# A change to a kernel

A Trainium2 kernel in raw Bass. Each change is traced through the code before it is run; then its result is given, and at the end why.

## The inputs

The reference program's inputs, by name, type and shape:

~~~text
L0_attn_x: float32 [2, 2048, 256]
L0_attn_Wq: float32 [2, 128, 256]
L0_attn_Wk: float32 [128, 256]
L0_attn_Wv: float32 [128, 256]
L0_attn_Wo: float32 [256, 256]
L0_ffn_Wg: float32 [256, 8]
L0_ffn_bg: float32 [8]
L0_ffn_Wt: float32 [256, 1]
L0_ffn_bt: float32 [1]
L0_ffn_W1: float32 [8, 256, 1024]
L0_ffn_b1: float32 [8, 1024]
L0_ffn_W2: float32 [8, 1024, 256]
L0_ffn_b2: float32 [8, 256]
L0_c: float32 [2, 256]
L0_wmod: float32 [256, 1536]
~~~

## The kernel

This version passes the check below. Parts that the changes do not touch are left out, as marked.

~~~python
from contextlib import ExitStack
import concourse.bass as bass
from concourse import mybir
F32 = mybir.dt.float32
F32R = mybir.dt.float32r
ALU = mybir.AluOpType
ACT = mybir.ActivationFunctionType
AX_X = mybir.AxisListType.X
P = 128
B, T, D = 2, 2048, 256
HS, NH = 128, 2
E, FF = 8, 1024
# ... lines 13 to 23 left out
HUGE = 3.0e38
# ... lines 25 to 35 left out
AHEAD, BEHIND = 4, 2
XS, PBUF, SUM_SLOTS = 8, 2, 4
# ... lines 38 to 41 left out
EARLY = 2 * SPLIT_FROM
# ... lines 43 to 76 left out
def chunks_of(i):
    return TIME[i] // 4 + 1
def width_of(i, chunk):
    return min(512, (TIME[i] + 1) * P - chunk * 512)
def stages_by_kind():
# ... lines 82 to 93 left out
    for k in ("S", "M"):
        kinds[k] = [(k, i, 4 * h + c) for i in range(TILES) for h in range(NH) for c in range(chunks_of(i))]
    kinds["N"] = [("N", i, h) for i in range(TILES) for h in range(NH) if chunks_of(i) > 1]
# ... lines 97 to 100 left out
STAGES = stages_by_kind()
AT = {stage: n + 1 for stages in STAGES.values() for n, stage in enumerate(stages)}
TOTAL = {kind: len(stages) for kind, stages in STAGES.items()}
# ... lines 104 to 115 left out
def parts_of(stage):
    kind, i, g = stage
    if stage in LATE:
        return []
    free_keys = [("PV", LAST_OLD, groups_of(LAST_OLD) - 1, "PE"), ("bT", POS[0, GT - 1], 0, "ACT")]
    if kind == "traw":
        return [("ACT", 600, free_keys), ("POOL", 1350, [("traw", i, 0, "ACT")])]
    if kind == "tsum":
        return [("DVE", 700, free_keys + [("tsum", i - 1, 0, "DVE")]), ("ACT", 600, [("tsum", i, 0, "DVE")])]
    if kind == "tlo":
        return [("DVE", 700, [("tsum", i, 0, "ACT"), ("tsum", min(i + 1, 3), 0, "DVE")])]
# ... lines 127 to 133 stand in the diff
        after = [("silu", 0, 0, "DVE"), ("wmod", late, 0, "SP")]
        if PRE_AFTER[i] is not None:
            after.append(("qkv", PRE_AFTER[i], 0, "PE"))
        return [("PE", 3600 if i == 2 else 1900, after),
                ("ACT", 600, [("pre", i, 0, "PE")]) if what == "gates" else ("DVE", 900, [("pre", i, 0, "PE")])]
    if kind == "wq":
        return [("ACT", 1250, [("wqkv", 0, 0, "SP")]), ("DVE", 1150, [("wq", 0, 0, "ACT")])]
# ... lines 141 to 143 left out
    if kind == "norm":
        n = ok(i + AHEAD) + ok(i - BEHIND)
        after = [("rstd", i - 2, 0, "POOL"), ("xa", i - 2 + AHEAD, 0, "DVE"), ("xb", i - 2 - BEHIND, 0, "ACT"),
                 ("Y", i - BEHIND, 0, "DVE"), ("x", i + AHEAD, 0, "SP")]
        if i + AHEAD >= XS:
            after.append(("Y", i + AHEAD - XS, 0, "DVE", 2600))
        return [("DVE", 600 * n + 60, after), ("POOL", 200, [("norm", i, 0, "DVE")]),
# ... lines 151 to 153 left out
    if kind == "xa":
        if i < XA_DVE:
            return [("DVE", 1450, [("rstd", i - AHEAD, 0, "POOL"), ("aT", i - 2, 0, "PE"), ("pre", 0, 0, "DVE")])]
        return [("DVE", 420, [("rstd", i - AHEAD, 0, "POOL"), ("aT", i - 2, 0, "PE")]),
                ("POOL", 1560, [("xa", i, 0, "DVE"), ("pre", PRE.index(("rows", BATCH[i])), 0, "DVE")])]
    if kind == "xb":
        return [("ACT", 480, [("rstd", i + BEHIND, 0, "POOL"), ("bT", i - 2, 0, "PE"), ("Y", i, 0, "DVE")])]
    if kind == "aT":
        return [("PE", 218, [("xa", i, 0, "DVE" if i < XA_DVE else "POOL"), ("qkv", i - 1, 0, "PE")]),
                ("ACT", 390, [("aT", i, 0, "PE"), ("qkv", i - 1, 0, "PE")]),
                ("DVE", 425, [("aT", i, 0, "ACT")])]
    if kind == "bT":
        return [("PE", 218, [("xb", i, 0, "ACT")]),
                ("ACT", 940, [("bT", i, 0, "PE"), ("pre", 2, 0, "DVE")])]
    if kind == "qkv":
        started = [("wo", B - 1, 2, "DVE")] if i == POS[1, 0] else []
        parts = [("PE", 1390, [("aT", i, 0, "DVE"), ("wq", 0, 0, "DVE")]),
                 ("ACT", 770, [("qkv", i, 0, "PE"), ("rope", i - 1, 0, "POOL")] + started)]
        return parts + [("DVE", 280, [("qkv", i, 0, "ACT")])] if TIME[i] >= EARLY else parts
    if kind == "rope":
        return [("POOL", 3300, [("qkv", i, 0, "ACT"), ("rotT", i - 1, 0, "PE"), ("cos", 0, 0, "SP")])]
    if kind == "rotT":
        was = [("S", i - QS, 4 + chunks_of(i - QS) - 1, "PE")] if i >= QS else []
        first = [("pre", len(PRE) - 1, 0, "PE")] if i == POS[1, 0] else []
        return [("PE", 330, [("rope", i, 0, "POOL")] + first), ("ACT", 680, [("rotT", i, 0, "PE")] + was),
                ("DVE", 750, [("rotT", i, 0, "ACT")])]
    if kind == "S":
        chunk = g % 4
        after = [("rotT", i, 0, "DVE")]
# ... lines 183 to 189 stand in the diff
            after.append(("T", i - PBUF, groups_of(i - PBUF) - 1, "PE"))
        return [("DVE", 230 + 1.05 * width_of(i, g % 4), after)]
    if kind == "N":
        return [("DVE", 200, [("M", i, 4 * g + chunks_of(i) - 1, "DVE")])]
    if kind == "E":
        after = [("N", i, g, "DVE") if chunks_of(i) > 1 else ("M", i, 4 * g, "DVE")]
        return [("ACT", 480 + 0.83 * P * (TIME[i] + 1), after + [("Y", i - SUM_SLOTS, 0, "DVE")])]
    if kind == "T":
        n, before = len(blocks_of(i, g)), PT_BEFORE[stage]
        after = [("PV", *before[1:], "PE")] if before else []
        parts = [("PE", 218 * n, [("E", i, 1, "ACT")]), ("ACT", 180 + 212 * n, [("T", i, g, "PE")] + after)]
        return parts + [("DVE", 150 + 269 * n, [("T", i, g, "ACT")])] if is_split(g) else parts
    if kind == "PV":
        after = [("T", i, g, "DVE" if is_split(g) else "ACT")]
        if g == 0:
            after += [("O", i - 1, 0, "DVE"), ("qkv", i, 0, "DVE" if TIME[i] >= EARLY else "ACT")]
        return [("PE", (353 if is_split(g) else 430) * len(blocks_of(i, g)), after)]
    if kind == "O":
        return [("ACT", 390, [("PV", i, groups_of(i) - 1, "PE"), ("Y", i - 1, 0, "PE")]),
                ("DVE", 425, [("O", i, 0, "ACT")])]
    if kind == "Y":
        return [("PE", 710, [("O", i, 0, "DVE"), ("wo", BATCH[i], 1, "DVE")]),
                ("DVE", 1300, [("Y", i, 0, "PE"), ("xb", i - 2, 0, "ACT")])]
    if kind == "gate":
        return [("PE", 1900, [("bT", QUARTER_ENDS[QUARTER_ORDER[i]], 0, "ACT")]), ("DVE", 230, [("gate", i, 0, "PE")])]
# ... lines 215 to 217 left out
PATIENCE = {
    "PE": {"aT": 853, "bT": 900, "qkv": 1076, "rotT": 985, "Y": 940, "pre": 1334, "gate": 1978, "S": 975,
# ... lines 220 to 222 left out
    "DVE": {"xa": -3943, "aT": -1508, "qkv": -1657, "rotT": -6407, "O": -1114, "Y": -1222, "norm": 94,
            "pre": -1071, "wq": 1020, "wo": 225, "G1": -3210, "G2": -3508, "gate": -4620, "tsum": 821,
            "tlo": -79, "M": -3080, "N": -1556, "T": -671},
    "POOL": {"xa": 1625, "rope": 2132, "norm": 1836, "rstd": 2160, "traw": 352, "split": -1582},
}
PASS_ON = {"PE": 260, "ACT": 120, "DVE": 120, "POOL": 130, "SP": 0}
# ... lines 229 to 239 left out
def order_stages(patience):
    queues, free, orders = {}, {}, {}
    ends = dict(LOADED)
    for stages in STAGES.values():
        for stage in stages:
            for engine, length, after in parts_of(stage):
                queues.setdefault((engine, stage[0]), []).append(
                    (stage, length, [x for x in after if x[:3] in AT or x[:4] in LOADED]))
                free[engine], orders[engine] = 0.0, []
    heads = {q: 0 for q in queues}
    last_in = {"T": [None] * T_BANKS, "M": [None] * M_BANKS}
    turn = {"T": 0, "M": 0}
    data_ready = {}
    while heads:
        best = None
        for (engine, kind), n in heads.items():
            stage, length, after = queues[engine, kind][n]
            if (engine, kind, n) not in data_ready:
                if any(x[:4] not in ends for x in after):
                    continue
                data_ready[engine, kind, n] = max(
                    [0.0] + [ends[x[:4]] + (PASS_ON[x[3]] if x[3] != engine else 70 * (engine != "PE"))
                             + (x[4] if len(x) > 4 else 0) for x in after])
            start = max(free[engine], data_ready[engine, kind, n])
            banks = None
            if engine == "PE":
                banks = "T" if kind in T_READER else "M" if kind in M_READER or kind == "pre" else None
# ... lines 267 to 275 left out
        _, engine, kind, stage, start, length, banks = best
# ... lines 277 to 286 left out
def idle_fill():
    fill, free = {}, 1000.0
    for stage in ORDER["PE"]:
        length = next(n for engine, n, _ in parts_of(stage) if engine == "PE")
        gap = ENDS[(*stage, "PE")] - length - free
        free = ENDS[(*stage, "PE")]
# ... lines 293 to 297 left out
def turns(kinds, banks):
    bank, before, last = {}, {}, [None] * banks
    for n, stage in enumerate(stage for stage in ORDER["PE"] if stage[0] in kinds):
# ... lines 301 to 305 left out
def adaln_block(nc, x, wqkvT, woT, wgt, bgt, w1, b1, w2, b2, c, wmod, cos, sin, ident, mask, out):
# ... lines 307 to 311 left out
    with outer:
        def sem(name):
            return outer.enter_context(nc.semaphore(name))
        def keep(name, shape, dt=F32):
            return outer.enter_context(nc.sbuf_tensor(name, shape, dt))
        banks = [outer.enter_context(nc.psum_tensor(f"bank{i}", [P, 512], F32)) for i in range(8)]
        h2f = keep("h2f", [P, B, PAIRS, KD, 2 * UTOK])
        ident_sb = keep("ident_sb", [P, P])
# ... lines 320 to 342 left out
        def keys_of(b, sb):
            return (sb(f"k{b}_hi", [P, T], F32R), sb(f"k{b}_lo", [P, T], F32R), sb(f"v{b}", [P, EARLY, HS]),
                    sb(f"v{b}_hi", [P, NT - EARLY, HS], F32R), sb(f"v{b}_lo", [P, NT - EARLY, HS], F32R))
# ... lines 346 to 351 left out
            keep("rest0", [P, KEYS_MORE])
        with ExitStack() as first:
            sb = with_(first)
            cos_sb, sin_sb = sb("cos_sb", [P, NT, HS // 2]), sb("sin_sb", [P, NT, HS // 2])
            rows = sb("rows", [P, B, 2, D])
            xa = sb("xa", [P, 2, D])
            hT_hi, hT_lo = sb("hT_hi", [P, KD * P], F32R), sb("hT_lo", [P, KD * P], F32R)
# ... lines 359 to 366 stand in the diff
        for _ in range(2):
            weight_slot()
        with ExitStack() as first:
            probs = [with_(first)(f"probs{i}", [P, NH, T]) for i in range(PBUF)]
        wqkv_raw = probs[1][:, 0, 0:KD * QKV].rearrange("p (k n) -> p k n", k=KD)
        h_hi, h_lo = keep("h_hi", [P, RING, UTOK], F32R), keep("h_lo", [P, RING, UTOK], F32R)
        g_sb = keep("g_sb", [P, 2, UTOK])
        p1_u3, u2 = keep("p1_u3", [P, UTOK]), keep("u2", [P, UTOK])
        c_sb = keep("c_sb", [P, 2, UTOK])
        with ExitStack() as first:
            sb = with_(first)
            wmod_raw = sb("wmod_raw", [P, KD, 6 * D])
            s_rows = sb("s_rows", [P, KD, B, P])
            wo_size = sb("wo_size", [P, 2 * D])
            wo_raw = sb("wo_raw", [P, NH, D])
            attn_gates = sb("attn_gates", [P, B, D])
# ... lines 383 to 389 left out
        k_hi, k_lo, v_sb, v_hi, v_lo = zip(keys0, keys1)
        with ExitStack() as first:
            sb = with_(first)
            pT = sb("pT", [P, WHOLE_SLOTS, 512])
            pT_hi, pT_lo = sb("pT_hi", [P, SPLIT_SLOTS, 512], F32R), sb("pT_lo", [P, SPLIT_SLOTS, 512], F32R)
            q_hi, q_lo = sb("q_hi", [P, QS, NH * P], F32R), sb("q_lo", [P, QS, NH * P], F32R)
            wo_hi, wo_lo = sb("wo_hi", [P, B, NH, D], F32R), sb("wo_lo", [P, B, NH, D], F32R)
            x_sb = sb("x_sb", [P, XS, D])
            x1_sb, y0_sb = sb("x1_sb", [P, 2, D]), sb("y0_sb", [P, D])
            xb = sb("xb", [P, 2, D])
            o_hi, o_lo = sb("o_hi", [P, NH * P], F32R), sb("o_lo", [P, NH * P], F32R)
            wgt_sb, bgt_sb, logits = sb("wgt_sb", [P, KD, GATE_WIDE * NG]), sb("bgt_sb", [P, NG]), sb("logits", [P, TILES, NG])
            weights = sb("weights", [P, NT, E])
            exp_z, row_a, row_b, thr_a, thr_b = (sb(n, [P, NT]) for n in ("exp_z", "row_a", "row_b", "thr_a", "thr_b"))
            c_cols = sb("c_cols", [P, KD, B])
            c_exp, c_sig, c_rec, s_cols = (sb(n, [P, KD, B]) for n in ("c_exp", "c_sig", "c_rec", "s_cols"))
            mod_cols = sb("mod_cols", [P, B, 2, KD])
            top, neg = sb("top", [P, 2, NH, 4]), sb("neg", [P, 2, NH])
            sums, rsums = sb("sums", [P, SUM_SLOTS, NH]), sb("rsums", [P, NH])
            stats, mv = sb("stats", [P, 2, 2, 6]), sb("mv", [P, 2, 2, 2])
            var_eps, ln_v, rs0, rs1, rs2, rs3, rstd = (sb(n, [P, 2, 2]) for n in (
                "var_eps", "ln_v", "rs0", "rs1", "rs2", "rs3", "rstd"))
            scaled_mean, less_mean = sb("scaled_mean", [P, 2]), sb("less_mean", [P, 2])
# ... lines 413 to 420 left out
        (l_ident, l_c, l_wmod, l_wqkv, l_wo, l_cos, l_sin, l_mask, l_wgt, l_bgt, l_b1, l_wgates, l_wrows) = s_ld
        s_x = [sem(f"s_x{i}") for i in range(XS)]
        s_st = [sem(f"s_st{i}") for i in range(2)]
        s_pre_d, act_c, dve_idle = sem("s_pre_d"), sem("act_c"), sem("dve_idle")
        pe_pre, dve_pre, act_pre = sem("pe_pre"), sem("dve_pre"), sem("act_pre")
        act_wq, dve_wq, dve_wo = sem("act_wq"), sem("dve_wq"), sem("dve_wo")
        pe_S, pe_T, pe_PV = sem("pe_S"), sem("pe_T"), sem("pe_PV")
# ... lines 428 to 433 left out
        dve_M, dve_N, dve_rot, dve_hT = sem("dve_M"), sem("dve_N"), sem("dve_rot"), sem("dve_hT")
# ... lines 435 to 442 left out
        pool_split, pool_tile = sem("pool_split"), sem("pool_tile")
# ... lines 444 to 462 left out
        def split_weights(pool, q, hi, lo, both, phases=range(len(SPLIT_PHASES))):
# ... lines 464 to 466 left out
            for phase in phases:
                if phase == 0:
# ... lines 469 to 471 left out
                    nc.gpsimd.tensor_tensor(w_sums[:, 0, :], a[:, 0, 1, :], a[:, 1, 1, :],
                                            ALU.add).then_inc(pool_split, 1)
# ... lines 474 to 507 left out
        def wait_alone(eng, *waits):
            waits = [(w, v if isinstance(v, int) else eng.to_reg(v)) for w, v in waits]
            eng.wait_ge(l_ident, 16)
# ... lines 511 to 517 left out
        o_ps = banks[7]
        def done(sem_, kind, i, g=0, times=1, minus=0):
            return sem_, AT[kind, i, g] * times - minus
        def score_bank(stage):
            return score[(AT["S", stage[1], stage[2]] - 1) % S_BANKS]
# ... lines 523 to 573 left out
        with nc.Block() as block:
            @block.sync
            def _(sp):
                def load_x(n):
                    sp.dma_start(x_sb[:, n % XS:n % XS + 1, :],
                                 xf[:, BATCH[n] * NT + TIME[n]:BATCH[n] * NT + TIME[n] + 1, :]).then_inc(s_x[n % XS], 16)
                def load_wmod(part, parts, loaded):
                    for k in range(KD):
                        sp.dma_start(wmod_raw[:, k, part * D:(part + parts) * D],
                                     wmod[k * P:(k + 1) * P, part * D:(part + parts) * D]).then_inc(loaded, 16)
                def load_angles(tiles):
                    for to, table, loaded in ((cos_sb, cos, l_cos), (sin_sb, sin, l_sin)):
                        sp.dma_start(to[:, tiles, :], table.rearrange("(t p) n -> p t n", p=P)[:, tiles, :]).then_inc(
                            loaded, 16)
                sp.dma_start(c_cols[:], c).then_inc(l_c, 16)
                load_x(0)
                load_wmod(0, 2, l_wrows)
                load_x(1)
# ... lines 592 to 598 stand in the diff
                sp.dma_start(wo_raw[:], woT.rearrange("(h p) n -> p h n", p=P)).then_inc(l_wo, 16)
                load_wmod(3, 2, l_wmod)
                for n in range(4, XS):
                    load_x(n)
                load_angles(slice(COS_FIRST, NT))
                sp.dma_start(bgt_sb[:], bgt.partition_broadcast(P)).then_inc(l_bgt, 16)
                for r in range(GATE_WIDE):
                    sp.dma_start(wgt_sb[:, :, r * NG:(r + 1) * NG], wgt.rearrange("(k p) n -> p k n", p=P)).then_inc(l_wgt, 16)
                sp.dma_start(b1_cols[:], b1).then_inc(l_b1, 16)
                sp.dma_start(b2_cols[:], b2.rearrange("e (k p) -> p e k", p=P), allow_slow_non_contiguous=True).then_inc(l_b2, 16)
                for i, (b, t) in enumerate(SEQ):
                    if i == WEIGHTS_AT:
                        sp.wait_ge(*done(pool_cos, "rope", TILES - 1))
                        sp.wait_ge(*done(pool_sin, "rope", TILES - 1))
                        for q in range(2):
                            load_weights(sp, q)
                    if i == TILES - 1:
                        for q in (2, 3):
                            sp.wait_ge(pool_split, (q - 1) * SPLIT_STEPS)
                            load_weights(sp, q)
                    sp.wait_ge(*done(dve_x1, "Y", i))
                    sp.dma_start(x1_dram[:, b * NT + t:b * NT + t + 1, :],
# ... lines 621 to 623 left out
                def load_gates(r):
                    b, e, p = parts(r * FS)[0:3]
                    if r > 0:
                        sp.wait_ge(dve_evict, r * 4)
                    sp.dma_start(g_rows[:].rearrange("p (t n) -> p t n", n=P),
# ... lines 629 to 631 left out
                def store_gates(b):
                    sp.wait_ge(dve_gT, b + 1)
                    sp.dma_start(gT_dram[b], o_out[:, b * P:(b + 1) * P]).then_inc(s_gT, 16)
                    sp.wait_ge(s_gT, (b + 1) * 16)
                def load_x1(v):
                    sp.dma_start(slabs[v % 4], x1_dram[:, v * UNIT:(v + 1) * UNIT, :]).then_inc(l_x1[v % 4], 16)
                def store(v):
                    sp.wait_ge(pool_out, 2 * v + 2 if v < 4 else 2 * v + 6)
                    sp.dma_start(of[:, v * UNIT:(v + 1) * UNIT, :], slabs[v % 4]).then_inc(s_out[v % 4], 16)
                def store_then_load(v):
                    store(v)
                    sp.wait_ge(s_out[v % 4], 16)
# ... lines 644 to 646 left out
                for q in range(4, B * E * FS):
# ... lines 648 to 651 left out
                    sp.wait_ge(pool_split, (q - 1) * SPLIT_STEPS)
                    load_weights(sp, q)
                    if q >= 9 and q % FS == 1:
                        load_gates((q - 9) // FS * 2 + 2)
                    if q == E * FS + 5:
                        sp.wait_ge(*done(pe_Y, "Y", TILES - 1))
                        sp.wait_ge(*done(pe_bT, "bT", TILES - 1))
                        sp.wait_ge(*done(dve_G2, "G2", B - 1, 0, G2_STEPS))
                        for s in s_st:
                            sp.wait_ge(s, TILES // 2 * 16 + 16)
                        for v in range(2):
                            load_x1(v)
                    if q == E * FS + 9:
                        store_then_load(0)
                        sp.wait_ge(pe_turn, FS)
# ... lines 667 to 674 left out
                for n in range(4):
                    v, i = 6 + n // 2, n % 2
                    sp.wait_ge(dve_out, n + 1)
                    sp.dma_start(of[:, v * UNIT + 2 * i:v * UNIT + 2 * i + 2, :],
                                 slabs[v % 4][:, 2 * i:2 * i + 2, :]).then_inc(s_out[v % 4], 16)
                for i, s in enumerate(s_out):
                    sp.wait_ge(s, 2 * 16 if i < 2 else 3 * 16)
            @block.tensor
            def _(pe):
# ... lines 684 to 722 left out
                def project(i, bank):
                    pe.wait_ge(*done(dve_O, "O", i))
                    pe.wait_ge(*wo_made(BATCH[i], 1))
                    for h in range(NH):
                        to, heads = bank[:, h * D:(h + 1) * D], slice(h * P, (h + 1) * P)
                        hi, lo = (w[:, BATCH[i], h, :] for w in (wo_hi, wo_lo))
                        nc.tensor.matmul(to, o_hi[:, heads], hi, start=True, stop=False)
                        nc.tensor.matmul(to, o_hi[:, heads], lo, start=False, stop=False)
                        last = nc.tensor.matmul(to, o_lo[:, heads], hi, start=False, stop=True)
                    last.then_inc(pe_Y, 1)
                def turn_tile(source, i, bank, turned_):
                    for k in range(KD):
                        last = nc.tensor.transpose(bank[:, k * P:(k + 1) * P], source[:, i % 2, k * P:(k + 1) * P],
                                                   ident_sb[:])
# ... lines 737 to 750 stand in the diff
                        wait_m_read(M_BEFORE[stage])
                        bank = m_banks[M_BANK[stage]]
                        if what == "rows":
                            pe.wait_ge(l_wrows, 16 * KD)
                            for k in range(KD):
                                last = nc.tensor.matmul(bank[:], s_rows[:, k, b, :], wmod_raw[:, k, 0:2 * D],
# ... lines 757 to 769 left out
                                        last = nc.tensor.matmul(
                                            bank[:, (m * KD + j) * B * COLS_WIDE:(m * KD + j + 1) * B * COLS_WIDE],
                                            wmod_raw[:, k, part * D + j * P:part * D + (j + 1) * P],
                                            s_rows[:, k, :, 0:COLS_WIDE], start=(k == 0), stop=(k == KD - 1))
                        last.then_inc(pe_pre, 1)
                    elif kind == "S":
                        h, chunk = g // 4, g % 4
# ... lines 777 to 798 stand in the diff
                        for j in blocks_of(i, g):
                            for h in range(NH):
                                c0 = ((j % 2) * NH + h) * P
                                last = nc.tensor.transpose(tr_ps[T_BANK[stage]][:, c0:c0 + P],
                                                           probs[i % PBUF][:, h, j * P:(j + 1) * P], ident_sb[:])
                        last.then_inc(pe_T, 1)
                    elif kind == "PV":
# ... lines 806 to 816 left out
                        o = o_ps[:, 0:NH * P]
# ... lines 818 to 843 left out
                    elif kind == "rotT":
# ... lines 845 to 847 left out
                        for h in range(NH + 1):
                            last = nc.tensor.transpose(m_banks[M_BANK[stage]][:, h * P:(h + 1) * P],
                                                       rot[:, h * P:(h + 1) * P], ident_sb[:])
# ... lines 851 to 915 left out
                def turned(source, bank, tiles, made_by):
                    for i, t in enumerate(tiles):
                        for k in range(KD):
                            last = nc.tensor.transpose(bank[:, i * D + k * P:i * D + (k + 1) * P],
                                                       source[:, k, t * P:(t + 1) * P], ident_sb[:])
# ... lines 921 to 927 left out
                def turn_gates(b):
                    nc.tensor.transpose(bank_b[:, 0:P], gates[:, b * NT:(b + 1) * NT, :].rearrange("p t e -> p (t e)"),
                                        ident_sb[:]).then_inc(pe_gT, 1)
# ... lines 931 to 958 left out
                for n in range(GROUPS + 1):
                    up = n < GROUPS
                    if up:
# ... lines 962 to 967 left out
                        else:
                            pe.wait_ge(dve_M, TOTAL["M"])
# ... lines 970 to 1024 left out
                for k in range(KD):
                    for half, bank in enumerate((bank_h, bank_b)):
# ... lines 1027 to 1030 left out
                        for i in range(2):
                            t = 2 * half + i
                            last = nc.tensor.transpose(bank[:, i * D + k * P:i * D + (k + 1) * P],
                                                       y_sb[:, 1, k, t * P:(t + 1) * P], ident_sb[:])
# ... lines 1035 to 1037 left out
            def _(act):
                act.preload_act_table_set("natural_log_exp_and_others")
                act.dma_start(ident_sb[:], ident).then_inc(l_ident, 16)
# ... lines 1041 to 1069 left out
                for stage in ORDER["ACT"]:
# ... lines 1071 to 1083 left out
                    elif kind == "E":
                        n = chunks_of(i)
# ... lines 1086 to 1088 left out
                        else:
                            act.wait_ge(*done(dve_M, "M", i, 4 * g))
                            bias = top[:, i % 2, g, 0:1]
                        if i >= SUM_SLOTS:
                            act.wait_ge(*done(dve_x1, "Y", i - SUM_SLOTS))
                        p = probs[i % PBUF][:, g, 0:(TIME[i] + 1) * P]
                        nc.scalar.activation(p, p, ACT.Exp, bias=bias, scale=-1.0,
                                             accum_out=sums[:, i % SUM_SLOTS, g:g + 1]).then_inc(act_E, 1)
                    elif kind == "T":
# ... lines 1098 to 1101 left out
                        to = pT_hi if is_split(g) else pT
                        nc.scalar.activation(to[:, PT_SLOT[stage], 0:n], tr_ps[T_BANK[stage]][:, 0:n],
                                             ACT.Copy).then_inc(act_T, 1)
                    elif kind == "O":
# ... lines 1106 to 1108 left out
                        nc.scalar.activation(o_hi[:], o_ps[:, 0:NH * P], ACT.Copy).then_inc(act_O, 1)
# ... lines 1110 to 1114 left out
                    elif kind == "qkv":
# ... lines 1116 to 1124 left out
                        to = v_hi[b][:, t - EARLY, :] if t >= EARLY else v_sb[b][:, t, :]
                        nc.scalar.activation(to, bank[:, ROT:QKV], ACT.Copy).then_inc(act_V, 1)
                    elif kind == "rotT":
                        bank = m_banks[M_BANK[stage]]
                        act.wait_ge(*done(pe_rotT, "rotT", i))
                        if i >= QS:
                            act.wait_ge(*done(pe_S, "S", i - QS, 4 + chunks_of(i - QS) - 1))
                        b, t = SEQ[i]
                        nc.scalar.activation(q_hi[:, i % QS, :], bank[:, 0:NH * P], ACT.Copy).then_inc(act_rot, 1)
                        nc.scalar.activation(k_hi[b][:, t * P:(t + 1) * P], bank[:, NH * P:ROT],
# ... lines 1135 to 1220 left out
                        act.wait_ge(pe_down, used(GROUPS - 1, "c21") + 1)
                    nc.scalar.activation(y_sb[:, u, k, :], y_banks[u][k], ACT.Identity, scale=og_cols[:, k:k + 1],
                                         bias=og_b2[:, k:k + 1]).then_inc(act_last, 1)
            @block.vector
            def _(dve):
                made = [0]
                def step(ins):
# ... lines 1228 to 1234 stand in the diff
                step(nc.vector.tensor_tensor(s_cols[:], c_cols[:], c_rec[:], ALU.mult))
                step(nc.vector.tensor_copy(s_rows[:], s_cols[:].unsqueeze(3).broadcast_to([P, KD, B, P])))
                step(nc.vector.memset(mv[:], 0.0))
                for s in s_st:
                    dve.sem_inc(s, 16)
                wide = lambda a: a[:].unsqueeze(2).broadcast_to([P, NT, E])
                def add_gate_bias(i, bank):
# ... lines 1242 to 1245 left out
                    nc.vector.tensor_tensor(logits[:, first:first + 4, :],
                                            bank[:, 0:4 * GATE_WIDE * NG].rearrange("p (t r n) -> p t r n", t=4, n=NG)[:, :, 0, :],
                                            bgt_sb[:].unsqueeze(1).broadcast_to([P, 4, NG]),
                                            ALU.add).then_inc(dve_logits, 1)
# ... lines 1250 to 1259 left out
                def gate_weights(i, first, last):
# ... lines 1261 to 1268 left out
                    step(3, lambda: nc.vector.tensor_tensor(less_max, exps, wide(row_b), ALU.mult))
                    step(4, lambda: nc.vector.tensor_scalar_add(thr_a[:], exp_z[:], 1.0))
                    step(5, lambda: nc.vector.reciprocal(thr_b[:], thr_a[:]))
                    step(6, lambda: nc.vector.tensor_scalar(thr_a[:], thr_b[:], MAX_THRESHOLD, None, ALU.mult))
                    step(7, lambda: nc.vector.tensor_tensor(exps, less_max, wide(thr_a), ALU.subtract))
                    step(8, lambda: nc.vector.scalar_tensor_tensor(weights[:], exps, 0.0, exps, ALU.is_ge,
                                                                   ALU.mult))
                    step(9, lambda: nc.vector.reduce_sum(row_a[:], weights[:], axis=AX_X))
                    step(10, lambda: nc.vector.scalar_tensor_tensor(row_b[:], row_a[:], 0.0, row_a[:], ALU.is_equal,
                                                                    ALU.add))
                    step(11, lambda: nc.vector.reciprocal(thr_b[:], row_b[:]))
                    step(12, lambda: nc.vector.tensor_tensor(gates[:, i * NT:(i + 1) * NT, :], weights[:], wide(thr_b),
                                                             ALU.mult))
                def residual(i, bank):
# ... lines 1283 to 1288 left out
                    nc.vector.scalar_tensor_tensor(y0_sb[:], bank[:, 0:D], rsums[:, 0:1], x_sb[:, i % XS, :],
                                                   ALU.mult, ALU.add).then_inc(dve_y0, 1)
# ... lines 1291 to 1294 left out
                    nc.vector.scalar_tensor_tensor(x1_sb[:, i % 2, :], bank[:, D:2 * D], rsums[:, 1:2],
                                                   y0_sb[:], ALU.mult, ALU.add).then_inc(dve_x1, 1)
# ... lines 1297 to 1316 left out
                for stage in ORDER["DVE"]:
# ... lines 1318 to 1329 left out
                                last = nc.vector.tensor_copy(mod_cols[:, n, 1, :], cols[:, n, 1, :, 0])
                            last.then_inc(dve_pre, 1)
                    elif kind == "wq":
                        dve.wait_ge(act_wq, 2)
                        heads, rest = slice(0, NH * HS), slice(NH * HS, QKV)
                        nc.vector.scalar_tensor_tensor(wqkv_lo[:, :, heads], wqkv_raw[:, :, heads], SCALE,
                                                       wqkv_hi[:, :, heads].bitcast(F32), ALU.mult,
# ... lines 1337 to 1346 stand in the diff
                            if n < WO_STEPS[g]:
                                dve.wait_ge(dve_wo, wo_made(i, g)[1] - WO_STEPS[g] + n)
                        raw, size = (out_gates if g == 2 else attn_gates)[:, i, :], wo_size[:, 0:D]
                        dve.wait_ge(act_pre, i + 1)
                        if STAGES["wo"].index(stage) > 0:
                            dve.wait_ge(dve_wo, wo_made(i, g)[1] - WO_STEPS[g])
                        if g != 1:
                            step(nc.vector.scalar_tensor_tensor(size, raw, -1.0, raw, ALU.mult, ALU.max), 1)
                            step(nc.vector.tensor_scalar(size, size, 0.25, None, ALU.max), 2)
                            step(nc.vector.tensor_scalar(raw, raw, 0.0, 2.0, ALU.is_ge, ALU.mult), 3)
                            step(nc.vector.scalar_tensor_tensor(raw, raw, 1.0, size, ALU.subtract, ALU.mult), 4)
                        else:
                            dve.wait_ge(l_wo, 16)
                            both = wo_size[:].rearrange("p (h n) -> p h n", h=NH)
                            step(nc.vector.tensor_tensor(both, wo_raw[:], attn_gates[:, i:i + 1, :].broadcast_to(
                                [P, NH, D]), ALU.mult), 1)
                            step(nc.vector.tensor_copy(wo_hi[:, i, :, :], both), 2)
                            step(nc.vector.tensor_tensor(wo_lo[:, i, :, :], both, wo_hi[:, i, :, :].bitcast(F32),
                                                         ALU.subtract), 3)
                    elif kind == "M":
                        h, chunk = g // 4, g % 4
                        dve.wait_ge(*done(pe_S, "S", i, g))
# ... lines 1369 to 1377 stand in the diff
                        nc.vector.tensor_reduce(neg[:, i % 2, g:g + 1], top[:, i % 2, g, 0:n], AX_X,
                                                ALU.min).then_inc(dve_N, 1)
                    elif kind == "aT":
                        dve.wait_ge(*done(act_hT, "aT", i))
                        nc.vector.tensor_tensor(hT_lo[:], tr_ps[T_BANK[stage]][:, 0:KD * P], hT_hi[:].bitcast(F32),
                                                ALU.subtract).then_inc(dve_hT, 1)
                    elif kind == "T":
# ... lines 1385 to 1394 left out
                    elif kind == "xa":
# ... lines 1396 to 1399 left out
                        nc.vector.tensor_scalar(xa[:, i % 2, :], x_sb[:, i % XS, :], mv[:, s % 2, 0, 0:1],
                                                rstd[:, s % 2, 0:1], ALU.subtract, ALU.mult).then_inc(dve_xa, 1)
                        if i < XA_DVE:
                            dve.wait_ge(*done(dve_xa, "xa", i))
                            dve.wait_ge(*rows_made(BATCH[i]))
                            nc.vector.tensor_tensor(xa[:, i % 2, :], xa[:, i % 2, :], rows[:, BATCH[i], 1, :],
                                                    ALU.mult).then_inc(dve_affine, 1)
                            dve.wait_ge(*xa_made(i, 1))
                            nc.vector.tensor_tensor(xa[:, i % 2, :], xa[:, i % 2, :], rows[:, BATCH[i], 0, :],
                                                    ALU.add).then_inc(dve_affine, 1)
                    elif kind == "rotT":
# ... lines 1411 to 1415 left out
                        nc.vector.tensor_tensor(k_lo[b][:, t * P:(t + 1) * P], bank[:, NH * P:ROT],
                                                k_hi[b][:, t * P:(t + 1) * P].bitcast(F32),
# ... lines 1418 to 1424 left out
                    elif kind == "O":
                        dve.wait_ge(*done(act_O, "O", i))
                        nc.vector.tensor_tensor(o_lo[:], o_ps[:, 0:NH * P], o_hi[:].bitcast(F32),
# ... lines 1428 to 1454 left out
                def evict(n, u):
# ... lines 1456 to 1461 left out
                    elif b + p == 0:
                        dve.wait_ge(act_raw, TOTAL["traw"])
                        dve.wait_ge(pool_traw, TOTAL["traw"])
                        dve.wait_ge(dve_sum, TOTAL["tsum"])
# ... lines 1466 to 1468 left out
                    to = acc_of(b, p, u) if e == 0 else y_sb[:, u, :, :]
                    for k in range(KD):
# ... lines 1471 to 1474 left out
                        nc.vector.scalar_tensor_tensor(to[:, k, :], y_banks[u][k], b2_cols[:, e, k:k + 1],
                                                       g_rows[:, u * UTOK:(u + 1) * UTOK], ALU.add,
                                                       ALU.mult).then_inc(dve_evict, 1)
                def out_gate_columns():
# ... lines 1479 to 1481 left out
                    nc.vector.tensor_tensor(own, out_gates[:, B - 1, :].rearrange("p (k n) -> p k n", k=KD),
                                            ident_sb[:].unsqueeze(1).broadcast_to([P, KD, P]), ALU.mult).then_inc(dve_og, 1)
# ... lines 1484 to 1486 left out
                    nc.vector.tensor_tensor(og_b2[:], og_cols[:], b2_cols[:, E - 1, :], ALU.mult).then_inc(dve_og, 1)
                def add_last(n, bank):
                    dve.wait_ge(pe_fin, n + 1)
                    for i in range(2):
                        t = 2 * n + i
                        tile = slabs[2 + t // UNIT][:, t % UNIT, :]
                        last = nc.vector.scalar_tensor_tensor(tile, bank[:, i * D:(i + 1) * D], g_cols[:, t:t + 1], tile,
                                                              ALU.mult, ALU.add)
                    last.then_inc(dve_out, 1)
                def scaled(to, bank, b, done_):
                    nc.vector.tensor_tensor(to.rearrange("p (t d) -> p t d", d=D),
                                            bank.rearrange("p (t d) -> p t d", d=D),
                                            out_gates[:, b:b + 1, :].broadcast_to([P, 2, D]),
                                            ALU.mult).then_inc(done_, 1)
# ... lines 1501 to 1573 left out
                for n in range(GROUPS + 1):
# ... lines 1575 to 1580 left out
                    if ups:
# ... lines 1582 to 1585 left out
                        nc.vector.tensor_tensor(u2[:], bank_b, p1_u3[:], ALU.add).then_inc(dve_u2, 1)
# ... lines 1587 to 1594 left out
                    if ups:
                        dve.wait_ge(dve_u2, n + 1)
                        dve.wait_ge(pe_prod, 7 * n + 4)
                        nc.vector.tensor_tensor(p1_u3[:], bank_g, u2[:], ALU.add).then_inc(dve_u3, 1)
# ... lines 1599 to 1606 left out
                        nc.vector.tensor_tensor(c_sb[:, 0, :], bank_h, p1_u3[:], ALU.add).then_inc(dve_c22, 1)
# ... lines 1608 to 1610 left out
                        nc.vector.tensor_tensor(c_sb[:, 1, :], bank_g, u2[:], ALU.add).then_inc(dve_c21, 1)
# ... lines 1612 to 1621 left out
                    if ups:
                        dve.wait_ge(pe_prod, 7 * n + 7)
                        dve.wait_ge(act_hi, tile_of(n, "c22") + 1)
                        nc.vector.tensor_tensor(c_sb[:, 0, :], bank_h, u2[:], ALU.add).then_inc(dve_c12, 1)
# ... lines 1626 to 1637 left out
                for half in (slice(0, UTOK // 2), slice(UTOK // 2, UTOK)):
                    nc.vector.tensor_scalar(y_sb[:, 1, KD - 1, half], y_banks[1][KD - 1][:, half],
                                            og_cols[:, KD - 1:KD], og_b2[:, KD - 1:KD], ALU.mult,
                                            ALU.add).then_inc(dve_last, 1)
# ... lines 1642 to 1644 left out
            def _(pool):
                def add_eps(i):
                    slot = i % 2
                    wait_alone(pool, done(dve_norm, "norm", i))
                    nc.gpsimd.tensor_scalar(var_eps[:, slot, :], mv[:, slot, :, 1], EPS, None,
                                            ALU.add).then_inc(pool_var, 1)
                def inverse_root(i):
# ... lines 1652 to 1654 left out
                    nc.gpsimd.tensor_tensor(rs1[:, slot, :], rs0[:, slot, :], rs0[:, slot, :],
                                            ALU.mult).then_inc(pool_ln, 1)
                    pool.wait_ge(*made(1))
                    nc.gpsimd.tensor_tensor(rs2[:, slot, :], rs1[:, slot, :], var_eps[:, slot, :],
                                            ALU.mult).then_inc(pool_ln, 1)
                    wait_alone(pool, made(2))
                    nc.gpsimd.tensor_scalar(rs3[:, slot, :], rs2[:, slot, :], -0.5, 1.5, ALU.mult,
                                            ALU.add).then_inc(pool_ln, 1)
                    pool.wait_ge(*made(3))
                    nc.gpsimd.tensor_tensor(rstd[:, slot, :], rs0[:, slot, :], rs3[:, slot, :],
                                            ALU.mult).then_inc(pool_ln, 1)
# ... lines 1666 to 1668 left out
                    nc.gpsimd.tensor_tensor(scaled_mean[:, slot:slot + 1], mv[:, slot, 1, 0:1], rstd[:, slot, 1:2],
                                            ALU.mult).then_inc(pool_ln, 1)
                    wait_alone(pool, made(5))
                    nc.gpsimd.tensor_scalar(less_mean[:, slot:slot + 1], scaled_mean[:, slot:slot + 1], -1.0, None,
                                            ALU.mult).then_inc(pool_ln, 1)
                for stage in ORDER["POOL"]:
                    kind, i, g = stage
                    if kind == "rope":
# ... lines 1677 to 1684 left out
                        for to, table, made in ((rot_c, cos_sb, pool_cos), (rot_s, sin_sb, pool_sin)):
                            nc.gpsimd.tensor_tensor(half(to), half(qk), table[:, t:t + 1, :].broadcast_to(
                                [P, 2 * (NH + 1), HS // 2]), ALU.mult).then_inc(made, 1)
# ... lines 1688 to 1694 left out
                        nc.gpsimd.tensor_tensor(turned(rot, 1), turned(rot_c, 1), turned(rot_s, 0),
                                                ALU.add).then_inc(pool_odd, 1)
                    elif kind == "xa":
                        pool.wait_ge(*done(dve_xa, "xa", i))
                        pool.wait_ge(*rows_made(BATCH[i]))
                        nc.gpsimd.tensor_tensor(xa[:, i % 2, :], xa[:, i % 2, :], rows[:, BATCH[i], 1, :],
                                                ALU.mult).then_inc(pool_xa, 1)
                        pool.wait_ge(*xa_made(i, 1))
                        nc.gpsimd.tensor_tensor(xa[:, i % 2, :], xa[:, i % 2, :], rows[:, BATCH[i], 0, :],
                                                ALU.add).then_inc(pool_xa, 1)
# ... lines 1705 to 1710 left out
                        pool.wait_ge(*done(act_raw, "traw", i))
                        nc.gpsimd.tensor_tensor(t_lo[0][:, part, :], h2f[:, 0, 0, k, u * UTOK:(u + 1) * UTOK],
                                                t_hi[0][:, part, :].bitcast(F32), ALU.subtract).then_inc(pool_traw, 1)
                    elif kind == "split":
                        if g == 0:
                            pool.wait_ge(*done(pe_rotT, "rotT", TILES - 1))
                            pool.wait_ge(*done(pe_qkv, "qkv", TILES - 1))
# ... lines 1718 to 1724 stand in the diff
                    k = 2 * b + p - 1
                    hi, lo = t_hi[p], t_lo[p]
                    for i, (part, source) in enumerate(((B11, x[:, 0:1, 0:UTOK]), (B21, x[:, 1:2, 0:UTOK]),
                                                        (B22, x[:, 1:2, UTOK:2 * UTOK]))):
                        pool.wait_ge(act_traw, 2 * k + min(i, 1) + 1)
                        nc.gpsimd.tensor_tensor(lo[:, part:part + 1, :], source,
                                                hi[:, part:part + 1, :].bitcast(F32),
                                                ALU.subtract).then_inc(pool_tlo, 1)
                def split(q):
# ... lines 1734 to 1737 left out
                    elif q == 2:
                        pool.wait_ge(pe_PV, TOTAL["PV"])
                    split_weights(pool, q, w1_hi[q % SLOTS], w1_lo[q % SLOTS], w2_both[q % SLOTS])
                def add(r):
# ... lines 1742 to 1744 left out
                    for u in range(2):
# ... lines 1746 to 1749 left out
                        for k in range(KD):
                            for half in (slice(0, UTOK // 2), slice(UTOK // 2, UTOK)):
                                last = nc.gpsimd.tensor_tensor(acc[:, k, half], acc[:, k, half],
                                                               y_sb[:, u, k, half], ALU.add)
                        last.then_inc(pool_acc, 1)
                def turn(k):
# ... lines 1756 to 1758 left out
                    nc.gpsimd.tensor_tensor(tile, tile, o_out[:], ALU.add).then_inc(pool_out, 1)
# ... lines 1760 to 1764 left out
                for n in range(GROUPS + 1):
                    if n == PARTIAL_FROM:
                        add((n - 2) // FS)
# ... lines 1768 to 1773 left out
                    if n > 1 and n % FS == 1 and n != PARTIAL_FROM:
                        add((n - 2) // FS)
                    if n in TURN_AT:
                        turn(TURN_AT[n])
def kernel(L0_attn_x, L0_attn_Wq, L0_attn_Wk, L0_attn_Wv, L0_attn_Wo, L0_ffn_Wg, L0_ffn_bg, L0_ffn_Wt, L0_ffn_bt,
# ... lines 1779 to 1788 left out
    mask = np.where(rows[None, :] > rows[:, None], np.float32(-2.0 ** 127), np.float32(0))
    arrays = {
# ... lines 1791 to 1804 left out
        "mask": mask.astype(np.float32),
# ... lines 1806 to 1814 left out
~~~

## The check

Each version is built for the chip and then run in the instruction-level simulator with its race detector on. The run must end, and the outputs must be finite and agree with the reference within bounds. A version can fail by a data race, a semaphore race, a deadlock, NaN or inf, wrong values, a read of memory that it has not written, or a refusal by the build. The simulator fills memory that was never written with NaN and refuses most reads of bytes that still belong to an earlier tile.

## Change 1, to the kernel above

~~~diff
--- before.py
+++ after.py
@@ -127,7 +127,7 @@
     if kind == "split":
         end = TILES - 1
         return [("POOL", SPLIT_PHASES[g], [("rope", end, 0, "POOL", 4500), ("rotT", end, 0, "PE"),
-                                           ("S", end, 4 + chunks_of(end) - 1, "PE")])]
+                                           ("M", end, 4 + chunks_of(end) - 1, "DVE")])]
     if kind == "pre":
         what, b = PRE[i]
         late = {"rows": 0, "gates": 1, "cols": 2}[what]
@@ -183,7 +183,7 @@
         n = AT[stage] - 1
         if n >= S_BANKS:
             after.append(("M", *STAGES["S"][n - S_BANKS][1:], "DVE"))
-        return [("PE", 3 * max(120, 0.443 * width_of(i, chunk)) + 110 * (chunk == chunks_of(i) - 1), after)]
+        return [("PE", 3 * max(120, 0.443 * width_of(i, chunk)) , after)]
     if kind == "M":
         after = [("S", i, g, "PE")]
         if i >= PBUF:
@@ -359,8 +359,8 @@
             wqkv_hi, wqkv_lo = sb("wqkv_hi", [P, KD, QKV], F32R), sb("wqkv_lo", [P, KD, QKV], F32R)
             qk = sb("qk", [P, ROT])
             rot_c, rot_s, rot = sb("rot_c", [P, ROT]), sb("rot_s", [P, ROT]), sb("rot", [P, ROT])
-            idle = sb("idle", [P, P])
-            mask_raw, mask_r, ident_r = sb("mask_raw", [P, P]), sb("mask_r", [P, P], F32R), sb("ident_r", [P, P], F32R)
+            mask_sb = sb("mask_sb", [P, 4 * P])
+        idle = mask_sb[:, 0:P]
         w1_raw = keep("w1_raw", [P, 2, KD, 2 * P])
         w2_raw = keep("w2_raw", [P, 2, 2, D])
         w_sums = keep("w_sums", [P, 4, P])
@@ -592,7 +592,7 @@
                 sp.dma_start(wqkv_raw, wqkvT.rearrange("(k p) n -> p k n", p=P)).then_inc(l_wqkv, 16)
                 load_angles(slice(0, COS_FIRST))
                 load_x(2)
-                sp.dma_start(mask_raw[:], mask).then_inc(l_mask, 16)
+                sp.dma_start(mask_sb[:, 3 * P:4 * P], mask).then_inc(l_mask, 16)
                 load_x(3)
                 load_wmod(2, 1, l_wgates)
                 load_wmod(5, 1, l_wgates)
@@ -737,14 +737,14 @@
                     last.then_inc(turned_, 1)
                 pe.wait_ge(dve_idle, 1)
                 for n in range(FIRST_FILL):
-                    nc.tensor.matmul(o_ps[:, 2 * P:3 * P], idle[:], idle[:], start=(n == 0), stop=False,
+                    nc.tensor.matmul(o_ps[:, 2 * P:3 * P], idle, idle, start=(n == 0), stop=False,
                                      skip_group_check=True)
                 pe.wait_ge(s_pre_d, 4)
                 pe.wait_ge(l_ident, 16)
                 for stage in ORDER["PE"]:
                     kind, i, g = stage
                     for _ in range(FILL.get(stage, 0) if stage != ORDER["PE"][0] else 0):
-                        nc.tensor.matmul(o_ps[:, 2 * P:3 * P], idle[:], idle[:], start=False, stop=False,
+                        nc.tensor.matmul(o_ps[:, 2 * P:3 * P], idle, idle, start=False, stop=False,
                                          skip_group_check=True)
                     if kind == "pre":
                         what, b = PRE[i]
@@ -777,22 +777,16 @@
                         if g == 0:
                             pe.wait_ge(*done(act_rot, "rotT", i, 0, 2))
                             pe.wait_ge(*done(dve_rot, "rotT", i))
-                            if i == 0:
-                                pe.wait_ge(s_pre_d, 7)
                         n = AT[stage] - 1
                         if n >= S_BANKS:
                             pe.wait_ge(dve_M, n + 1 - S_BANKS)
                         w, b = width_of(i, chunk), BATCH[i]
                         keys = slice(chunk * 512, chunk * 512 + w)
-                        diag = chunk == chunks_of(i) - 1
                         q1, q2 = (q[:, i % QS, h * P:(h + 1) * P] for q in (q_hi, q_lo))
                         o = score_bank(stage)
                         nc.tensor.matmul(o[:, 0:w], q1, k_hi[b][:, keys], start=True, stop=False)
                         nc.tensor.matmul(o[:, 0:w], q1, k_lo[b][:, keys], start=False, stop=False)
-                        last = nc.tensor.matmul(o[:, 0:w], q2, k_hi[b][:, keys], start=False, stop=not diag)
-                        if diag:
-                            last = nc.tensor.matmul(o[:, w - P:w], ident_r[:], mask_r[:], start=False, stop=True)
-                        last.then_inc(pe_S, 1)
+                        nc.tensor.matmul(o[:, 0:w], q2, k_hi[b][:, keys], start=False, stop=True).then_inc(pe_S, 1)
                     elif kind == "T":
                         pe.wait_ge(*done(act_E, "E", i, NH - 1))
                         wait_t_read(T_BEFORE[stage])
@@ -1228,7 +1222,7 @@
                     made[0] += 1
                     ins.then_inc(s_pre_d, 1)
                     dve.wait_ge(s_pre_d, made[0])
-                nc.vector.memset(idle[:], 0.0).then_inc(dve_idle, 1)
+                nc.vector.memset(mask_sb[:, 0:3 * P], 0.0).then_inc(dve_idle, 1)
                 dve.wait_ge(act_c, 1)
                 step(nc.vector.tensor_scalar_add(c_sig[:], c_exp[:], 1.0))
                 step(nc.vector.reciprocal(c_rec[:], c_sig[:]))
@@ -1337,10 +1331,6 @@
                                                        ALU.subtract).then_inc(dve_wq, 1)
                         nc.vector.tensor_tensor(wqkv_lo[:, :, rest], wqkv_raw[:, :, rest],
                                                 wqkv_hi[:, :, rest].bitcast(F32), ALU.subtract).then_inc(dve_wq, 1)
-                        dve.wait_ge(l_ident, 16)
-                        nc.vector.tensor_copy(ident_r[:], ident_sb[:]).then_inc(s_pre_d, 1)
-                        dve.wait_ge(l_mask, 16)
-                        nc.vector.tensor_copy(mask_r[:], mask_raw[:]).then_inc(s_pre_d, 1)
                     elif kind == "wo":
                         def step(ins, n):
                             ins.then_inc(dve_wo, 1)
@@ -1369,9 +1359,15 @@
                         if i >= PBUF:
                             dve.wait_ge(*done(pe_T, "T", i - PBUF, groups_of(i - PBUF) - 1))
                         w = width_of(i, chunk)
-                        nc.vector.tensor_scalar(probs[i % PBUF][:, h, chunk * 512:chunk * 512 + w],
-                                                score_bank(stage)[:, 0:w], -1.0, HUGE, ALU.mult, ALU.min,
-                                                accum_out=top[:, i % 2, h, chunk:chunk + 1]).then_inc(dve_M, 1)
+                        to, highest = probs[i % PBUF][:, h, chunk * 512:chunk * 512 + w], top[:, i % 2, h, chunk:chunk + 1]
+                        if chunk == chunks_of(i) - 1:
+                            if i == 0:
+                                dve.wait_ge(l_mask, 16)
+                            nc.vector.tensor_tensor_reduce(to, score_bank(stage)[:, 0:w], mask_sb[:, 4 * P - w:4 * P], -1.0,
+                                                           HUGE, ALU.add, ALU.min, accum_out=highest).then_inc(dve_M, 1)
+                        else:
+                            nc.vector.tensor_scalar(to, score_bank(stage)[:, 0:w], -1.0, HUGE, ALU.mult, ALU.min,
+                                                    accum_out=highest).then_inc(dve_M, 1)
                     elif kind == "N":
                         n = chunks_of(i)
                         dve.wait_ge(*done(dve_M, "M", i, g * 4 + n - 1))
@@ -1718,7 +1714,7 @@
                             pool.wait_ge(*done(pe_aT, "aT", TILES - 1))
                             pool.wait_ge(*xa_made(TILES - 1))
                             pool.wait_ge(*done(pool_odd, "rope", TILES - 1))
-                            pool.wait_ge(pe_S, TOTAL["S"])
+                            pool.wait_ge(dve_M, TOTAL["M"])
                         split_weights(pool, i, w1_hi[i], w1_lo[i], w2_both[i], (g,))
                 def tokens(b, p):
                     x = h2f[:, b, p, :, :]
~~~

### Trace

1. Hunks in order.
 - `split` in `parts_of`: its third dependency changes from `("S", end, ..., "PE")` to `("M", end, ..., "DVE")`.
 - `S` in `parts_of`: the 110 extra length for a diagonal chunk goes.
 - Allocation: `idle`, `mask_raw`, `mask_r` and `ident_r` become one `mask_sb` [P, 512], with `idle = mask_sb[:, 0:P]`.
 - SP: the mask DMA goes to `mask_sb[:, 3P:4P]`, semaphore `l_mask`.
 - PE: the fill matmuls take `idle` in place of `idle[:]`.
 - PE `S`: the wait `s_pre_d` 7 and the `ident_r`/`mask_r` matmul go, and the third matmul carries `stop=True` and `pe_S`.
 - DVE start: the memset covers `mask_sb[:, 0:3P]`, semaphore `dve_idle`.
 - DVE `wq`: two copies, two waits and two `s_pre_d` increments go.
 - DVE `M`: diagonal chunks use `tensor_tensor_reduce` with `mask_sb`, others keep `tensor_scalar`.
 - Pool `split`: the wait becomes `dve_M` at `TOTAL["M"]`.

2. Schedule lines. `kinds["S"]` and `kinds["M"]` come from one comprehension over "S" and "M", so `("M", end, 4 + chunks_of(end) - 1)` exists in `AT`. `M` has a single DVE part, so the key is produced. `ORDER` is recomputed with shorter `S` stages. `order_stages` places a part only when all its `after` keys are in `ends`, so each new order still respects the listed dependencies. The T and M bank choices and `T_BEFORE` and `M_BEFORE` also derive from that order, so they move with it. Some lines of that function are left out.

3. Space and layout. Formerly the four [P, P] fp32 tensors took 4 * 512 = 2048 B per partition; `mask_sb` takes 512 * 4 = 2048 B. `idle` was first of the four and is now the first 512 B of `mask_sb`, so its offset does not move. This region is released when the `with` ends, and later `keep` tensors reuse it. `w1_raw` has 2*2*256*4 = 4096 B and `w2_raw` 4096 B, together the size of `cos_sb` plus `sin_sb` (4096 B each). From the printed allocation order the early weight loads therefore land on the angle tables, which SP guards with `pool_cos` and `pool_sin`, while the mask lies further on. Size and position close this.

4. Who writes the mask operand? Columns 0 to 383 come from the DVE memset and columns 384 to 511 from the DMA; the two ranges are disjoint. The DMA source is the [P, P] `mask`, and the destination is [P, P].
 The diagonal `M` reads `mask_sb[:, 4 * P - w:4 * P]`. `width_of` gives w = 128, 256, 384 or 512 for a last chunk, so the start column is 384, 256, 128 or 0. All are inside the tensor, and the last 128 columns always hold the triangle, matching the diagonal key block.

5. Is the DMA awaited? `if i == 0: dve.wait_ge(l_mask, 16)` stands before the first diagonal instruction. The `M` queue is in list order, tile 0 first, and tile 0's last chunk for h = 0 precedes all later diagonal chunks. There is one DMA on `l_mask` here, so 16 is the full count that the Trainium skill's DMA page requires before data is complete.

6. Is the memset ordered before a DVE read of it? The Trainium skill's VectorE page warns that the same engine's program order does not make a read after write safe. There is a chain: the memset increments `dve_idle`; PE has `pe.wait_ge(dve_idle, 1)` before its fill; the `S` matmuls follow and increment `pe_S`; the `M` stage begins with `dve.wait_ge(*done(pe_S, "S", i, g))`. That orders the memset before every mask read. The fills read only columns 0 to 127, after the same `dve_idle` wait, so the DMA into columns 384 to 511 never meets them.

7. Counts of `s_pre_d`. The DVE steps give 1 (`tensor_scalar_add`), 2 (`reciprocal`), 3 (`tensor_tensor`), 4 (`tensor_copy`) and 5 (`memset mv`). The removed copies gave 6 and 7. The printed waits are `dve.wait_ge(s_pre_d, made[0])` up to 5 and `pe.wait_ge(s_pre_d, 4)`; the wait for 7 is deleted with its producers. No printed wait above 5 remains, so no hang is shown. Several lines are left out.

8. Removed `l_ident` wait on DVE. `ident_sb` is read by DVE in `out_gate_columns`, far later. PE waited `l_ident` before its ordered stages, and DVE stages wait on PE results from those stages, such as `pe_S`. The ordering survives by that route.

9. Operand legality. The new instruction reads one PSUM tensor (`score_bank(stage)[:, 0:w]`) and one SBUF tensor (`mask_sb`). The PSUM page allows at most one tensor input from PSUM. All are fp32 over 128 partitions starting at partition 0, so the two-quadrant hang needs two SBUF inputs and does not apply. The output and the accumulator are SBUF. The builder's exact signature is not printed; the arguments read as output, two inputs, scale -1.0, start value `HUGE`, `ALU.add`, `ALU.min`.

10. Values. Under that reading the output is -(score + mask) and the accumulator is the minimum starting from 3.0e38. An unmasked column gives -score, the value `tensor_scalar` gives in other chunks. A masked one gives 2^127, about 1.7e38, which is below `HUGE` and finite. `E` computes exp(-p + bias) with the bias being the minimum, so masked entries give exp of a huge negative number, which is 0. Formerly PE added the same -2^127 before negation, so the result agrees. Should the scale apply to the score alone, masked entries would not come out as 0; only that unseen definition stands in the way.

11. PE `S`. The group opens with `start=True` over 0:w and the third matmul ends it with `stop=True` over the same range. `.then_inc(pe_S, 1)` fires once per stage on that last matmul, and TensorE completes matmuls in program order, so the count is unchanged. DVE reads the bank after `pe_S`, and PE rewrites it after `dve_M, n + 1 - S_BANKS`. Both `M` branches increment `dve_M` once, so `TOTAL["M"]` is reachable.

12. Overwriting the mask. Pool's `split` writes weight slots over this region. The last reader of the mask is now a DVE `M`, and `pool.wait_ge(dve_M, TOTAL["M"])` covers all of them. Since each `M` waited for its `S`, this also implies `pe_S` at its total, so fills issued before the last `S` remain covered. Whether a fill may follow the last `S` lies in the omitted part of `idle_fill`.

13. Can the later Pool wait close a cycle? SP at `i == TILES - 1` waits `pool_split` before it handles the last `Y`. The last `M` needs `pe_T` of tile TILES - 3, which needs `E` of that tile, which needs `Y` of TILES - 7, and those stores were already issued. The printed prerequisites of the last `M` do not include the last store. The scheduler also lists the M dependency for `split`, so Pool's order is consistent with it.

14. Weighing. The riskiest new access is DVE reading `mask_sb`, both at its first use and at its overlay. The first use is closed by `l_mask` 16 and the `dve_idle` to `pe_S` chain, and the end by `dve_M, TOTAL["M"]`. What remains is the meaning of `tensor_tensor_reduce` and the recomputed order. The forecast is a pass.

Verdict before the run: it passes the check (chance of passing: 80 in 100).

### Result

The version passed the check.

## Why change 1 passed

A near version failed with a data race:

~~~text
RaceCondition: Single-core race (core 0)
WRITE(w2_both1) without proper synchronization with prior op READ(mask_sb) which is DVE instruction #785, but this WRITE is only synchronized with DVE instructions through #783.
Prior Instruction I-17839 : DVE TENSOR_TENSOR_REDUCE_ADD_MIN wait:S[pe_T]>=128 out=[dt.float32@probs1_set+3584:[[4096, 128], [1, 512]], dt.float32@top_set+15:[[16, 128], [1, 1]]] in=[dt.float32@bank1_set:[[512, 128], [1, 512]], dt.float32@mask_sb_set:[[512, 128], [1, 512]], 300000000000000000000000000000000000000, -1] isa_opcode=174 verify=True op_name=TENSOR_TENSOR_REDUCE_ADD_MIN rd1_en=True subdim=0 shape=CustomDveShape.TTSS imm2=0.0 row=1 perf_max=0 stateful=False 
[cut]
~~~

From that version to this one:

~~~diff
--- before.py
+++ after.py
@@ -128,5 +128,5 @@
         end = TILES - 1
         return [("POOL", SPLIT_PHASES[g], [("rope", end, 0, "POOL", 4500), ("rotT", end, 0, "PE"),
-                                           ("S", end, 4 + chunks_of(end) - 1, "PE")])]
+                                           ("M", end, 4 + chunks_of(end) - 1, "DVE")])]
     if kind == "pre":
         what, b = PRE[i]
@@ -1715,5 +1715,5 @@
                             pool.wait_ge(*xa_made(TILES - 1))
                             pool.wait_ge(*done(pool_odd, "rope", TILES - 1))
-                            pool.wait_ge(pe_S, TOTAL["S"])
+                            pool.wait_ge(dve_M, TOTAL["M"])
                         split_weights(pool, i, w1_hi[i], w1_lo[i], w2_both[i], (g,))
                 def tokens(b, p):
~~~

The weak point is the end of the mask's life. `mask_sb` sits in a scoped region whose bytes later tensors reuse; the near version's message names `w2_both1` as one of them. The change moves the mask's last reader from PE (the `ident_r`/`mask_r` matmul) to DVE (`tensor_tensor_reduce`).

In the kernel before the change, `pool.wait_ge(pe_S, TOTAL["S"])` was enough, because `pe_S` counted the PE instructions that read the mask. After the change `pe_S` is only what lets the last `M` start, so it cannot show that `M` has finished reading.

The near version kept that wait. Its run reports `WRITE(w2_both1)` against `READ(mask_sb)` by DVE instruction #785, with the write ordered only through #783. The named instruction is the new TENSOR_TENSOR_REDUCE_ADD_MIN, reading 512 mask columns.

This version waits `pool.wait_ge(dve_M, TOTAL["M"])`, and both `M` branches end in `.then_inc(dve_M, 1)`, so every mask read is complete before `split_weights`. The deciding rule is that the waits before an overwrite must prove that the last reader has completed: the message shows it, and the architecture page of the Trainium skill says engines synchronize only through semaphores.

The near version on a chip was not run; this pass is a simulator result.

The trace in hindsight. Step 12 decided it: it names the overwrite by Pool's `split`, the last DVE reader and the `dve_M` wait, and the near version's message confirms that overlap. Recounted: 2048 B before and after, five `s_pre_d` steps, TILES - 3 and TILES - 7. Steps 9 and 10 rested on an unprinted signature; the pass settles that the build accepts the call and that scale and mask combine acceptably, and the message shows inputs bank, mask, 3e38 and -1. Step 7's unseen waits and step 12's doubt about a fill after the last `S` led to no failure in this run. The recomputed order of step 2 also ran.

To carry over. When a change moves the last read of a reused buffer from one engine to another, check that the wait before the overwrite proves the new reader's completion and not only the event that lets that reader start.
